# Reworked interleaving of the opening phase: adjacency transposes, first-group matmul steps, block statistics and x loads

A Trainium2 kernel in raw Bass, reviewed for correctness before it was run.

## The reference

~~~python
import numpy as np
import jax
import jax.numpy as jnp
def _softmax(x, axis=-1):
    return jax.nn.softmax(x, axis=axis)
def _gelu(x):
    return jax.nn.gelu(x, approximate=True)
def _silu(x):
    return jax.nn.silu(x)
def _sigmoid(x):
    return jax.nn.sigmoid(x)
def _layernorm(x, axis=-1, eps=1e-05):
    m = jnp.mean(x, axis=axis, keepdims=True)
    v = jnp.var(x, axis=axis, keepdims=True)
    return (x - m) / jnp.sqrt(v + eps)
def _scatter_add(tgt, idx, src, axis=0):
    return tgt.at[idx].add(src)
def _segment_sum(src, seg, n):
    return jax.ops.segment_sum(src, seg, n)
kernel_name = 'mk_adj_preln_d2_adj_r2_9ce8bd'
def setup_inputs(seed: int=0):
    np.random.seed(seed)
    _w = jnp.asarray
    def _rec_inputs():
        import jax
        import jax.numpy as jnp
        _gk = jax.random.key(seed)
        x = 7.22e-05 + 1 * jax.random.normal(jax.random.fold_in(_gk, 1), (2048, 512), jnp.float32)
        _a = jax.random.bernoulli(jax.random.fold_in(_gk, 2), 0.00390625, (2048, 2048))
        _a = jnp.logical_or(_a, jnp.swapaxes(_a, -1, -2))
        _a = jnp.logical_or(_a, jnp.eye(2048, dtype=bool))
        _af = _a.astype(jnp.float32)
        _d = jnp.maximum(_af.sum(-1), 1.0) ** (-0.5)
        _af = _af * _d[..., :, None] * _d[..., None, :]
        adj = _af
        return (x, adj)
    x, adj = _rec_inputs()
    def _L0_gnn_setup():
        import jax, jax.numpy as jnp
        import numpy as np
        N = 4096
        D = 512
        def adjacent_mat(adj):
            adj = adj + jnp.eye(adj.shape[0], dtype=adj.dtype)
            deg = jnp.sum(adj, axis=1)
            dinv = jnp.where(deg > 0, deg ** (-0.5), 0.0).astype(adj.dtype)
            return dinv[:, None] * adj * dinv[None, :]
        key = jax.random.key(seed)
        k1, k2 = jax.random.split(key)
        x = jax.random.normal(k1, (N, D), dtype=jnp.float32)
        Coefficient2 = 1e-08 * jnp.ones((N, N), dtype=jnp.float32)
        A = jax.random.uniform(k2, (N, N), dtype=jnp.float32)
        return {'x': x, 'Coefficient2': Coefficient2, 'A': A}
    _L0_gnn_all = _L0_gnn_setup()
    _L0_gnn_in = {k: v for k, v in _L0_gnn_all.items() if k in ()}
    del _L0_gnn_all
    def _L1_gnn_setup():
        import jax, jax.numpy as jnp
        import numpy as np
        NBITS = 4
        N_NODES = 4096
        IN_F = 512
        OUT_F = 512
        def _act_quant(x, alpha, b):
            n = float(2 ** b - 1)
            xd = x / alpha
            xc = jnp.minimum(xd, 1.0)
            xq = jnp.round(xc * n) / n
            return xq * alpha
        def _weight_quant(w, alpha, b):
            n = float(2 ** b - 1)
            wd = w / alpha
            wc = jnp.clip(wd, -1.0, 1.0)
            wq = jnp.round(jnp.abs(wc) * n) / n * jnp.sign(wc)
            return wq * alpha
        key = jax.random.key(seed)
        k1, k2, k3 = jax.random.split(key, 3)
        stdv = 1.0 / np.sqrt(OUT_F)
        inp = {'input': jax.random.uniform(k1, (N_NODES, IN_F), dtype=jnp.float32), 'adj': jax.random.uniform(k2, (N_NODES, N_NODES), dtype=jnp.float32), 'adj_scaling_factor': jnp.float32(2.0), 'weight': jax.random.uniform(k3, (IN_F, OUT_F), minval=-stdv, maxval=stdv, dtype=jnp.float32), 'wgt_alpha': jnp.float32(3.0), 'act_alpha': jnp.float32(1.0), 'act_alpha2': jnp.float32(1.0)}
        return inp
    _L1_gnn_all = _L1_gnn_setup()
    _L1_gnn_in = {k: v for k, v in _L1_gnn_all.items() if k in ('adj_scaling_factor', 'weight', 'wgt_alpha', 'act_alpha', 'act_alpha2')}
    del _L1_gnn_all
    return {'x': x, 'adj': adj, 'L1_gnn_adj_scaling_factor': _L1_gnn_in['adj_scaling_factor'], 'L1_gnn_weight': _L1_gnn_in['weight'], 'L1_gnn_wgt_alpha': _L1_gnn_in['wgt_alpha'], 'L1_gnn_act_alpha': _L1_gnn_in['act_alpha'], 'L1_gnn_act_alpha2': _L1_gnn_in['act_alpha2']}
def reference(x, adj, L1_gnn_adj_scaling_factor, L1_gnn_weight, L1_gnn_wgt_alpha, L1_gnn_act_alpha, L1_gnn_act_alpha2):
    import jax
    import jax.numpy as jnp
    def _L0_gnn_ref(x, Coefficient2, A):
        import jax, jax.numpy as jnp
        import numpy as np
        N = 4096
        D = 512
        def adjacent_mat(adj):
            adj = adj + jnp.eye(adj.shape[0], dtype=adj.dtype)
            deg = jnp.sum(adj, axis=1)
            dinv = jnp.where(deg > 0, deg ** (-0.5), 0.0).astype(adj.dtype)
            return dinv[:, None] * adj * dinv[None, :]
        A_c = jax.lax.stop_gradient(A)
        adj = adjacent_mat((A_c + A_c.T) * 0.5)
        y = Coefficient2 @ adj
        y = y @ x
        return y
    def _L1_gnn_ref(input, adj, adj_scaling_factor, weight, wgt_alpha, act_alpha, act_alpha2):
        import jax, jax.numpy as jnp
        import numpy as np
        NBITS = 4
        N_NODES = 4096
        IN_F = 512
        OUT_F = 512
        def _act_quant(x, alpha, b):
            n = float(2 ** b - 1)
            xd = x / alpha
            xc = jnp.minimum(xd, 1.0)
            xq = jnp.round(xc * n) / n
            return xq * alpha
        def _weight_quant(w, alpha, b):
            n = float(2 ** b - 1)
            wd = w / alpha
            wc = jnp.clip(wd, -1.0, 1.0)
            wq = jnp.round(jnp.abs(wc) * n) / n * jnp.sign(wc)
            return wq * alpha
        bit = NBITS
        wb = bit - 1
        mean = jax.lax.stop_gradient(jnp.mean(weight))
        std = jax.lax.stop_gradient(jnp.std(weight, ddof=1))
        w_norm = (weight - mean) / std
        weight_q = _weight_quant(w_norm, wgt_alpha, wb)
        x = _act_quant(input, act_alpha, bit)
        wgt_delta = wgt_alpha / (2 ** (bit - 1) - 1)
        act_delta = act_alpha / (2 ** bit - 1)
        support = jnp.matmul(x / act_delta, weight_q / wgt_delta)
        support = support * act_delta * wgt_delta
        support = jax.nn.relu(support)
        support_q = _act_quant(support, act_alpha2, bit)
        support_delta = act_alpha2 / (2 ** bit - 1)
        output = jnp.matmul(adj / adj_scaling_factor, support_q / support_delta)
        return output * adj_scaling_factor * support_delta
    h = jnp.maximum(_layernorm(x, axis=-1), 0.0)
    x = x + _L0_gnn_ref(h, adj, adj)
    h = jnp.maximum(_layernorm(x, axis=-1), 0.0)
    x = x + _L1_gnn_ref(h, adj, L1_gnn_adj_scaling_factor, L1_gnn_weight, L1_gnn_wgt_alpha, L1_gnn_act_alpha, L1_gnn_act_alpha2)
    return x
_drawn_inputs = setup_inputs
def setup_inputs(seed=0):
    import zlib
    import numpy as np
    out = dict(_drawn_inputs(seed))
    spreads = {}
    factors = {}
    for name, (base, spread) in spreads.items():
        noise = np.random.default_rng([zlib.crc32(name.encode()), seed]).standard_normal(out[name].shape)
        drawn = base * np.exp(spread * noise) if base else spread * noise
        out[name] = jnp.asarray(drawn.astype(out[name].dtype))
    for name, factor in factors.items():
        out[name] = (out[name] * factor).astype(out[name].dtype)
    return out
~~~

## The kernel before

This version passed the check below.

~~~python
from contextlib import ExitStack
import concourse.bass as bass
from concourse import mybir
ALU = mybir.AluOpType
ACT = mybir.ActivationFunctionType
AX_X = mybir.AxisListType.X
F32 = mybir.dt.float32
F32R = mybir.dt.float32r
BF16 = mybir.dt.bfloat16
P = 128
GROUP = 4
RING = 2
A_STAGE = 3
STAGE = 4
LN_EPS = 1e-5
ACT_LEVELS = 15.0
WGT_LEVELS = 7.0
ROUND = 12582912.0
FREE = 1
TINY = 2.0 ** -100
def chain_plans(starts):
    plans = {"act": {}, "dve": {}, "pe": {}}
    for j, s in enumerate(starts):
        for eng, parts in (("dve", ((s, 0), (s + 2, 1), (s + 4, 2), (s + 7, 3))),
                           ("act", ((s + 1, 0), (s + 3, 1), (s + 5, 2), (s + 6, 3))),
                           ("pe", ((s + 3, 2), (s + 4, 3)))):
            for k, part in parts:
                plans[eng].setdefault(k, []).append((j, part))
    return plans
def wait_for(eng, sem, value):
    if isinstance(value, int) and value <= 0:
        return
    eng.wait_ge(sem, value)
def gnn_layers_kernel(
    nc: bass.Bass,
    x: bass.AP,
    adj: bass.AP,
    weight: bass.AP,
    params: bass.AP,
    out: bass.AP,
):
    N, D = x.shape
    NB = N // P
    NG = NB // GROUP
    DC = D // P
    GC = GROUP * P
    STEPS = NG * NB
    assert N % (P * GROUP) == 0 and D == 512 and NB == NG * GROUP and DC == GROUP
    u_dram = nc.dram_tensor("u_scratch", [N, D], F32).ap()
    x1_dram = nc.dram_tensor("x1_scratch", [N, D], F32).ap()
    adj_rows = adj.rearrange("(k p) n -> p k n", p=P)
    x_rows = x.rearrange("(k p) d -> p k d", p=P)
    u_rows = u_dram.rearrange("(k p) d -> p k d", p=P)
    x1_rows = x1_dram.rearrange("(k p) d -> p k d", p=P)
    out_rows = out.rearrange("(k p) d -> p k d", p=P)
    w_rows = weight.rearrange("(c p) n -> p c n", p=P)
    plans = chain_plans([1, 3, 5, 8])
    last_plans = chain_plans([1, 3, 5, 7])
    SHELLS = [1, 2, 3, 0]
    PIECES = []
    HELD = []
    for at, t in enumerate(SHELLS):
        PIECES.append((t, t))
        for c in SHELLS[at + 1:]:
            PIECES += [(c, t), (t, c)]
        HELD.append(len(PIECES) - 1)
    FIRST_K = [t * GROUP + r for t in SHELLS for r in range(GROUP)]
    X_BEFORE = {2: 0, 7: 1, 11: 2, 13: 3}
    PE_OPENING = ([("piece", n) for n in range(8)]
                  + [("step", 0), ("piece", 8), ("step", 1), ("piece", 9), ("piece", 10), ("step", 2),
                     ("piece", 11), ("step", 3), ("piece", 12), ("step", 4), ("piece", 13), ("step", 5),
                     ("piece", 14), ("step", 6), ("piece", 15)] + [("step", n) for n in range(7, NB)])
    STATS_AFTER = {3: 0, 9: 1, 12: 2, 14: 3}
    OPENING = []
    for what, n in PE_OPENING:
        if what == "piece":
            OPENING.append((what, n))
            if n in HELD:
                OPENING.append(("degree", HELD.index(n)))
            if n in STATS_AFTER:
                OPENING.append(("stats", STATS_AFTER[n]))
        else:
            if n == 0:
                OPENING.append((what, 0))
            if n + 1 < NB:
                OPENING.append((what, n + 1))
    assert len(PIECES) == NG * NG and NG == 4
    LINKS_CHAINS = 7 * GROUP
    with ExitStack() as ctx:
        def sb(name, shape, dt, where=ctx):
            return where.enter_context(nc.sbuf_tensor(name, shape, dt))
        def pb(name, shape, dt):
            return ctx.enter_context(nc.psum_tensor(name, shape, dt))
        def sem(name):
            return ctx.enter_context(nc.semaphore(name))
        adjT = sb("adjT", [P, NB, N], F32)
        with ExitStack() as left:
            vec = sb("vec", [P, NB, D], F32, left)
        sq_wide = sb("sq_wide", [P, NB, D], F32R)
        with ExitStack() as before_wq:
            ones = sb("ones", [P, P], F32, before_wq)
        wq = sb("wq", [P, DC, D], BF16)
        ident16 = sb("ident16", [P, P], BF16)
        par = sb("par", [P, 4], F32)
        ipar = sb("ipar", [P, 4], F32)
        delta = sb("delta", [P, 4], F32)
        levels = sb("levels", [P, 2], F32)
        kappa = sb("kappa", [P, 1], F32)
        dinv = sb("dinv", [P, NB], F32)
        stats = sb("stats", [P, GROUP, 6], F32)
        mv = sb("mv", [P, GROUP, 2], F32)
        var_ = sb("var_", [P, NB], F32)
        root = sb("root", [P, NB], F32)
        rs = sb("rs", [P, NB], F32)
        newton = sb("newton", [P, NB], F32)
        nbias = sb("nbias", [P, GROUP], F32)
        gscale = sb("gscale", [P, NB], F32)
        gbias = sb("gbias", [P, NB], F32)
        wst = sb("wst", [P, 2 * DC + 2], F32)
        rowpart = sb("rowpart", [P, NG, NB], F32)
        colpart = sb("colpart", [P, NG * NB], F32)
        rowsum = sb("rowsum", [P, NB], F32)
        colsum = sb("colsum", [P, NB], F32)
        deg = sb("deg", [P, NB], F32)
        halves = sb("halves", [P, 4 * RING, D], F32R)
        hi, lo, vhi, vlo = (halves[:, i * RING:(i + 1) * RING, :] for i in range(4))
        hi_wide, lo_wide = (halves[:, i * 2 * RING:(i + 1) * 2 * RING, :] for i in range(2))
        with ExitStack() as early:
            a_stage = sb("a_stage", [P, A_STAGE, GROUP, GC], F32, early)
            ident32 = sb("ident32", [P, P], F32, early)
        rows = sb("rows", [P, GROUP, D], F32)
        h2q = sb("h2q", [P, D], BF16)
        h2qT = sb("h2qT", [P, DC, P], BF16)
        with ExitStack() as first:
            b_stage = sb("b_stage", [P, STAGE, GC], F32, first)
            w_sb = sb("w_sb", [P, DC, D], F32, first)
        sq = sb("sq", [P, NB, D], BF16)
        acc = pb("acc", [P, GROUP, D], F32)
        bank = [pb(f"bank{i}", [P, GC], F32) for i in range(GROUP)]
        sup = bank[0]
        t16 = bank[1][:, :].bitcast(BF16)
        vhi32 = vhi.bitcast(F32)
        def step(phase, q, k):
            return phase * STEPS + q * NB + k
        def held(n):
            r = n % GROUP
            if n < 2 * GROUP:
                return adjT[:, r, 0:GC]
            return a_stage[:, HELD[n // GROUP] % A_STAGE, r, :]
        def slots(phase, q, k):
            n = step(phase, q, k)
            if phase < 2:
                return hi[:, k % RING, :], lo[:, k % RING, :], n - RING + 1
            free = n - 2 * RING + 1
            if isinstance(q, int):
                free = max(free, min(n - RING + 1, 2 * STEPS))
            return hi_wide[:, k % (2 * RING), :], lo_wide[:, k % (2 * RING), :], free
        params_loaded = sem("params_loaded")
        w_loaded = sem("w_loaded")
        x_loaded = [sem(f"x_loaded{i}") for i in range(NG)]
        a_loaded = [sem(f"a_loaded{i}") for i in range(A_STAGE)]
        ident_made = sem("ident_made")
        ident_zeroed = sem("ident_zeroed")
        ones_made = sem("ones_made")
        a_rowsummed = sem("a_rowsummed")
        bank_filled = [sem(f"bank_filled{i}") for i in range(GROUP)]
        bank_drained = [sem(f"bank_drained{i}") for i in range(GROUP)]
        w_stat = sem("w_stat")
        w_total = sem("w_total")
        w_mean = sem("w_mean")
        var_made = sem("var_made")
        root_made = sem("root_made")
        norm_made = sem("norm_made")
        g_made = sem("g_made")
        wq_made = sem("wq_made")
        link_sem = sem("link_sem")
        b_loaded = [sem(f"b_loaded{i}") for i in range(STAGE)]
        b_formed = sem("b_formed")
        hi_made = sem("hi_made")
        lo_made = sem("lo_made")
        vhi_made = sem("vhi_made")
        vlo_made = sem("vlo_made")
        steps_done = sem("steps_done")
        acc_ready = sem("acc_ready")
        acc_drained = sem("acc_drained")
        u_made = sem("u_made")
        u_stored = sem("u_stored")
        u_loaded = [sem(f"u_loaded{i}") for i in range(NG)]
        xr_loaded = [sem(f"xr_loaded{i}") for i in range(GROUP)]
        x1_stored = [sem(f"x1_stored{i}") for i in range(GROUP)]
        x1_loaded = [sem(f"x1_loaded{i}") for i in range(GROUP)]
        out_stored = [sem(f"out_stored{i}") for i in range(GROUP)]
        h2_made = sem("h2_made")
        h2q_made = sem("h2q_made")
        h2qT_ready = sem("h2qT_ready")
        h2qT_made = sem("h2qT_made")
        sup_ready = sem("sup_ready")
        sup_made = sem("sup_made")
        sq_widened_act = sem("sq_widened_act")
        sq_widened_dve = sem("sq_widened_dve")
        sq_made = sem("sq_made")
        root_weights = NG + 1
        root_block = root_weights + 1
        block = ctx.enter_context(nc.Block())
        @block.sync
        def _(sp):
            sp.sem_inc(u_stored, FREE * 16)
            for n, (rg, cg) in enumerate(PIECES):
                if n in X_BEFORE:
                    group_rows = slice(SHELLS[X_BEFORE[n]] * GROUP, (SHELLS[X_BEFORE[n]] + 1) * GROUP)
                    sp.dma_start(vec[:, group_rows, :], x_rows[:, group_rows, :]
                                 ).then_inc(x_loaded[X_BEFORE[n]], 16)
                before = n - A_STAGE
                wait_for(sp, bank_filled[GROUP - 1], before + 1)
                wait_for(sp, a_rowsummed, before + 1)
                if before in HELD:
                    sp.wait_ge(b_formed, GROUP * (HELD.index(before) + 1))
                sp.dma_start(a_stage[:, n % A_STAGE, :, :],
                             adj_rows[:, rg * GROUP:(rg + 1) * GROUP, cg * GC:(cg + 1) * GC]
                             ).then_inc(a_loaded[n % A_STAGE], 16)
            sp.wait_ge(bank_filled[GROUP - 1], len(PIECES) - 1)
            sp.wait_ge(a_rowsummed, len(PIECES) - 1)
            def load_b(q):
                for k in range(NB):
                    sp.wait_ge(hi_made, step(0, q, k) - STAGE + 1)
                    sp.wait_ge(lo_made, step(0, q, k) - STAGE + 1)
                    sp.dma_start(b_stage[:, k % STAGE, :],
                                 adj_rows[:, k, bass.ds(q * GC, GC)]).then_inc(b_loaded[k % STAGE], 16)
                    if k == 7:
                        store_u(q - 1)
            def store_u(q):
                sp.wait_ge(u_made, GROUP * (q + 1))
                sp.dma_start(u_rows[:, bass.ds(q * GROUP, GROUP), :], rows[:, :, :]).then_inc(u_stored, 16)
            with sp.Fori(1, NG) as q:
                load_b(q)
            sp.dma_start(w_sb[:, :, :], w_rows).then_inc(w_loaded, 16)
            for g in range(NG - 1):
                sp.wait_ge(vlo_made, step(0, NG - 1, GROUP * (g + 1)))
                sp.wait_ge(vhi_made, step(0, NG - 1, GROUP * (g + 1)))
                if g == 0:
                    sp.wait_ge(u_stored, 16 * (FREE + NG - 1))
                sp.dma_start(vec[:, g * GROUP:(g + 1) * GROUP, :],
                             u_rows[:, g * GROUP:(g + 1) * GROUP, :]).then_inc(u_loaded[g], 16)
            store_u(NG - 1)
            sp.wait_ge(u_stored, 16 * (FREE + NG))
            sp.wait_ge(vlo_made, STEPS)
            sp.wait_ge(vhi_made, STEPS)
            sp.dma_start(vec[:, NB - GROUP:NB, :], u_rows[:, NB - GROUP:NB, :]).then_inc(u_loaded[NG - 1], 16)
            for j in range(GROUP):
                sp.dma_start(rows[:, j, :], x_rows[:, j, :]).then_inc(xr_loaded[j], 16)
            def store_x1(q):
                for j in range(GROUP):
                    sp.wait_ge(acc_drained, GROUP * (NG + q) + j + 1)
                    sp.dma_start(x1_rows[:, bass.ds(q * GROUP + j, 1), :], rows[:, j:j + 1, :]
                                 ).then_inc(x1_stored[j], 16)
            with sp.Fori(1, NG) as q:
                store_x1(q - 1)
                for j in range(GROUP):
                    sp.wait_ge(sq_made, GROUP * (q - 1) + j + 1)
                    sp.dma_start(rows[:, j:j + 1, :], x_rows[:, bass.ds(q * GROUP + j, 1), :]
                                 ).then_inc(xr_loaded[j], 16)
            store_x1(NG - 1)
            for j in range(GROUP):
                sp.wait_ge(sq_made, GROUP * (NG - 1) + j + 1)
                sp.wait_ge(x1_stored[j], 16 * NG)
                sp.dma_start(rows[:, j, :], x1_rows[:, j, :]).then_inc(x1_loaded[j], 16)
            def store_out(q):
                for j in range(GROUP):
                    sp.wait_ge(acc_drained, GROUP * (2 * NG + q) + j + 1)
                    sp.dma_start(out_rows[:, bass.ds(q * GROUP + j, 1), :], rows[:, j:j + 1, :]
                                 ).then_inc(out_stored[j], 16)
            with sp.Fori(1, NG) as q:
                store_out(q - 1)
                for j in range(GROUP):
                    sp.wait_ge(out_stored[j], 16 * q)
                    sp.dma_start(rows[:, j:j + 1, :], x1_rows[:, bass.ds(q * GROUP + j, 1), :]
                                 ).then_inc(x1_loaded[j], 16)
            store_out(NG - 1)
            for j in range(GROUP):
                sp.wait_ge(out_stored[j], 16 * NG)
        @block.gpsimd
        def _(pool):
            nc.gpsimd.memset(ident32[:, :], 0.0).then_inc(ident_zeroed, 1)
            nc.gpsimd.memset(ident16[:, :], 0.0).then_inc(ident_zeroed, 1)
            nc.gpsimd.memset(ones[:, :], 1.0).then_inc(ones_made, 1)
            pool.wait_ge(ident_zeroed, 2)
            for m in (ident32, ident16):
                nc.gpsimd.affine_select(out=m[:, :], in_=m[:, :], compare_op=ALU.not_equal, fill=1.0,
                                        base=0, pattern=[[-1, P]], channel_multiplier=1
                                        ).then_inc(ident_made, 1)
            def split_step(n, s, k):
                pool.wait_ge(vhi_made, n + 1)
                wait_for(pool, steps_done, n - RING + 1)
                nc.gpsimd.tensor_tensor(vlo[:, s % RING, :], vec[:, k, :], vhi32[:, s % RING, :],
                                        ALU.subtract).then_inc(vlo_made, 1)
            def split_low(phase, q):
                for k in range(NB):
                    split_step(step(phase, q, k), k, k)
            def form_held(shell):
                piece, t = HELD[shell], SHELLS[shell]
                pool.wait_ge(a_loaded[piece % A_STAGE], 16 * (piece // A_STAGE + 1))
                if shell > 1:
                    pool.wait_ge(a_rowsummed, piece + 1)
                    pool.wait_ge(bank_filled[GROUP - 1], piece + 1)
                for kk in range(GROUP):
                    pool.wait_ge(bank_drained[kk], piece if shell < NG - 1 else piece + 1)
                if shell == 1:
                    pool.wait_ge(hi_made, GROUP)
                    pool.wait_ge(lo_made, GROUP)
                for r in range(GROUP):
                    nc.gpsimd.tensor_tensor(held(shell * GROUP + r), a_stage[:, piece % A_STAGE, r, :],
                                            adjT[:, t * GROUP + r, 0:GC], ALU.add).then_inc(b_formed, 1)
            for what, n in OPENING:
                if what == "degree":
                    form_held(n)
                elif what == "step":
                    split_step(n, n, FIRST_K[n])
            with pool.Fori(1, NG) as q:
                split_low(0, q)
            for phase in range(1, 2):
                split_low(phase, 0)
                with pool.Fori(1, NG) as q:
                    split_low(phase, q)
            pool.wait_ge(lo_made, 2 * STEPS)
            for k in range(NB):
                hi_slot, lo_slot, free = slots(2, 0, k)
                pool.wait_ge(hi_made, step(2, 0, k) + 1)
                pool.wait_ge(steps_done, free)
                nc.gpsimd.tensor_tensor(lo_slot, adjT[:, k, 0:GC], hi_slot.bitcast(F32), ALU.subtract
                                        ).then_inc(lo_made, 1)
        @block.scalar
        def _(act):
            act.sem_inc(h2qT_made, FREE)
            act.sem_inc(sup_made, FREE)
            act.dma_start(par[:, :], params[:, :]).then_inc(params_loaded, 16)
            def take_root(count, width):
                act.wait_ge(var_made, count)
                nc.scalar.activation(root[:, 0:width], var_[:, 0:width], ACT.Sqrt).then_inc(root_made, 1)
            def drain_piece(n):
                rg, cg = PIECES[n]
                if n == len(PIECES) - 1:
                    act.wait_ge(lo_made, 2 * GROUP)
                for kk in range(GROUP):
                    kb = cg * GROUP + kk
                    act.wait_ge(bank_filled[kk], n + 1)
                    nc.scalar.activation(adjT[:, kb, rg * GC:(rg + 1) * GC], bank[kk][:, :], ACT.Copy,
                                         accum_out=colpart[:, rg * NB + kb:rg * NB + kb + 1]
                                         ).then_inc(bank_drained[kk], 1)
            def split_first(n):
                wait_for(act, steps_done, n - RING + 1)
                if n % GROUP == 0:
                    act.wait_ge(norm_made, n // GROUP + 1)
                k = FIRST_K[n]
                nc.scalar.activation(vec[:, k, :], vec[:, k, :], ACT.Relu, bias=gbias[:, k:k + 1],
                                     scale=gscale[:, k:k + 1]).then_inc(g_made, 1)
                act.wait_ge(g_made, n + 1)
                nc.scalar.activation(vhi[:, n % RING, :], vec[:, FIRST_K[n], :], ACT.Copy
                                     ).then_inc(vhi_made, 1)
                act.wait_ge(b_formed, n + 1)
                nc.scalar.activation(hi[:, n % RING, :], held(n), ACT.Copy).then_inc(hi_made, 1)
            for what, n in OPENING:
                if what == "piece":
                    drain_piece(n)
                elif what == "degree":
                    take_root(n + 1, 2 * GROUP)
                elif what == "step":
                    split_first(n)
            def split_high(phase, q, k):
                n = step(phase, q, k)
                hi_slot, _, free = slots(phase, q, k)
                wait_for(act, steps_done, free)
                if phase < 2:
                    if phase == 1 and isinstance(q, int) and k % GROUP == 0:
                        act.wait_ge(u_loaded[k // GROUP], 16)
                    nc.scalar.activation(vhi[:, k % RING, :], vec[:, k, :], ACT.Copy).then_inc(vhi_made, 1)
                if phase == 0:
                    act.wait_ge(b_formed, n + 1)
                    piece = b_stage[:, k % STAGE, :]
                else:
                    piece = adjT[:, k, bass.ds(q * GC, GC)]
                nc.scalar.activation(hi_slot, piece, ACT.Copy).then_inc(hi_made, 1)
            def weight_sums(k):
                if k < DC:
                    if k == 0:
                        act.wait_ge(w_loaded, 16)
                    wait_for(act, w_stat, k)
                    nc.scalar.activation(bank[3][:, :], w_sb[:, k, :], ACT.Copy,
                                         accum_out=wst[:, k:k + 1]).then_inc(w_stat, 1)
                elif 6 <= k < 6 + DC:
                    if k == 6:
                        act.wait_ge(w_mean, 1)
                    act.wait_ge(w_stat, DC + k - 6)
                    nc.scalar.activation(bank[3][:, :], w_sb[:, k - 6, :], ACT.Square,
                                         bias=wst[:, 2 * DC:2 * DC + 1],
                                         accum_out=wst[:, DC + k - 6:DC + k - 5]).then_inc(w_stat, 1)
                elif k == 11:
                    take_root(root_weights, 1)
            def widen(k):
                if k == 0:
                    act.wait_ge(vlo_made, 2 * STEPS)
                act.wait_ge(sq_made, k + 1)
                nc.scalar.activation(sq_wide[:, k, :], sq[:, k, :], ACT.Copy).then_inc(sq_widened_act, 1)
            def chain(g, j, part):
                i = g * GROUP + j
                if part == 0:
                    take_root(root_block + i, 1)
                elif part == 1:
                    act.wait_ge(norm_made, NG + 1 + i)
                    act.wait_ge(x1_stored[j], 16 * (g + 1))
                    nc.scalar.activation(rows[:, j, :], rows[:, j, :], ACT.Relu, bias=nbias[:, 0:1],
                                         scale=rs[:, 0:1]).then_inc(h2_made, 1)
                elif part == 2:
                    act.wait_ge(h2qT_ready, i + FREE + 1)
                    act.wait_ge(sup_ready, i + FREE)
                    nc.scalar.activation(h2qT[:, :, :], t16[:, 0:D].rearrange("p (c r) -> p c r", c=DC),
                                         ACT.Copy).then_inc(h2qT_made, 1)
                else:
                    act.wait_ge(sup_ready, i + FREE + 1)
                    nc.scalar.activation(rows[:, j, :], sup[:, :], ACT.Relu, scale=delta[:, 2:3]
                                         ).then_inc(sup_made, 1)
            def group(phase, q, plan, g=None):
                for k in range(NB):
                    if phase == 2 and isinstance(q, int) and k < NB // 2:
                        widen(k)
                    split_high(phase, q, k)
                    if phase == 1 and isinstance(q, int):
                        weight_sums(k)
                    for j, part in plan.get(k, ()):
                        chain(g, j, part)
            with act.Fori(1, NG) as q:
                group(0, q, {})
            group(1, 0, {})
            with act.Fori(1, NG) as q:
                group(1, q, plans["act"], q - 1)
            group(2, 0, last_plans["act"], NG - 1)
            with act.Fori(1, NG) as q:
                group(2, q, {})
        @block.vector
        def _(dve):
            links = [0, 0]
            rounds = [0]
            def link(ins):
                links[1] += 1
                ins.then_inc(link_sem, 1)
                dve.wait_ge(link_sem, rounds[0] + links[0] + links[1])
            def links_close(times, per=None):
                assert per is None or links[1] == per, links
                links[0] += links[1] * times
                links[1] = 0
                rounds[0] = 0
            def rsqrt(width, requests):
                v, y, a = var_[:, 0:width], rs[:, 0:width], newton[:, 0:width]
                dve.wait_ge(root_made, requests)
                link(nc.vector.reciprocal(y, root[:, 0:width]))
                if width == 1:
                    link(nc.vector.scalar_tensor_tensor(out=a, in0=y, scalar=v, in1=y,
                                                        op0=ALU.mult, op1=ALU.mult))
                else:
                    link(nc.vector.tensor_tensor(a, y, v, ALU.mult))
                    link(nc.vector.tensor_tensor(a, a, y, ALU.mult))
                link(nc.vector.tensor_scalar(a, a, -0.5, 1.5, ALU.mult, ALU.add))
                link(nc.vector.tensor_tensor(y, y, a, ALU.mult))
            dve.wait_ge(params_loaded, 16)
            link(nc.vector.reciprocal(ipar[:, :], par[:, :]))
            link(nc.vector.tensor_scalar(delta[:, 0:1], par[:, 2:3], 1.0 / ACT_LEVELS, None, ALU.mult))
            link(nc.vector.tensor_scalar(delta[:, 1:2], par[:, 1:2], 1.0 / WGT_LEVELS, None, ALU.mult))
            link(nc.vector.tensor_tensor(delta[:, 2:3], delta[:, 0:1], delta[:, 1:2], ALU.mult))
            link(nc.vector.tensor_scalar(delta[:, 3:4], par[:, 3:4], 1.0 / ACT_LEVELS, None, ALU.mult))
            link(nc.vector.tensor_tensor(kappa[:, :], par[:, 0:1], ipar[:, 0:1], ALU.mult))
            link(nc.vector.tensor_tensor(kappa[:, :], kappa[:, :], delta[:, 3:4], ALU.mult))
            link(nc.vector.tensor_scalar(levels[:, :], ipar[:, 2:4], ACT_LEVELS, None, ALU.mult))
            links_close(1)
            def sum_piece(n):
                rg, cg = PIECES[n]
                dve.wait_ge(a_loaded[n % A_STAGE], 16 * (n // A_STAGE + 1))
                nc.vector.tensor_reduce(out=rowpart[:, cg, rg * GROUP:(rg + 1) * GROUP],
                                        in_=a_stage[:, n % A_STAGE, :, :], op=ALU.add, axis=AX_X
                                        ).then_inc(a_rowsummed, 1)
            def statistics(shell):
                dve.wait_ge(x_loaded[shell], 16)
                for j in range(GROUP):
                    ins = nc.vector.bn_stats(out=stats[:, j, :], in_=vec[:, SHELLS[shell] * GROUP + j, :])
                link(ins)
                for j in range(GROUP):
                    ins = nc.vector.bn_aggr(out=mv[:, j, :], in_=stats[:, j, :])
                link(ins)
                link(nc.vector.tensor_scalar(var_[:, 0:GROUP], mv[:, :, 1], LN_EPS, None, ALU.add))
            def degrees(shell):
                blocks = slice(SHELLS[shell] * GROUP, (SHELLS[shell] + 1) * GROUP)
                deg_t = deg[:, blocks]
                dve.wait_ge(a_rowsummed, HELD[shell] + 1)
                for b in range(GROUP):
                    dve.wait_ge(bank_drained[b], HELD[shell] + 1)
                link(nc.vector.tensor_reduce(out=rowsum[:, blocks], in_=rowpart[:, :, blocks]
                                             .rearrange("p c b -> p b c"), op=ALU.add, axis=AX_X))
                link(nc.vector.tensor_reduce(out=colsum[:, blocks],
                                             in_=colpart[:, :].rearrange("p (c b) -> p b c", c=NG)[:, blocks, :],
                                             op=ALU.add, axis=AX_X))
                link(nc.vector.tensor_tensor(deg_t, rowsum[:, blocks], colsum[:, blocks], ALU.add))
                link(nc.vector.tensor_scalar(deg_t, deg_t, 0.5, 1.0, ALU.mult, ALU.add))
                nc.vector.tensor_scalar(var_[:, GROUP:2 * GROUP], deg_t, TINY, None, ALU.max
                                        ).then_inc(var_made, 1)
                rsqrt(2 * GROUP, shell + 1)
                link(nc.vector.scalar_tensor_tensor(out=dinv[:, blocks], in0=deg_t, scalar=0.0,
                                                    in1=rs[:, GROUP:2 * GROUP], op0=ALU.is_gt, op1=ALU.mult))
                link(nc.vector.tensor_tensor(gscale[:, blocks], rs[:, 0:GROUP], dinv[:, blocks], ALU.mult))
                nc.vector.scalar_tensor_tensor(out=gbias[:, blocks], in0=mv[:, :, 0], scalar=-1.0,
                                               in1=gscale[:, blocks], op0=ALU.mult, op1=ALU.mult
                                               ).then_inc(norm_made, 1)
            def split_first(n):
                dve.wait_ge(hi_made, n + 1)
                wait_for(dve, steps_done, n - RING + 1)
                nc.vector.tensor_tensor(lo[:, n % RING, :], held(n), hi[:, n % RING, :].bitcast(F32),
                                        ALU.subtract).then_inc(lo_made, 1)
            for what, n in OPENING:
                if what == "piece":
                    for m in ([n] if n < 9 else [9, 10] if n == 9 else [n + 1] if n + 1 < len(PIECES) else []):
                        sum_piece(m)
                elif what == "degree":
                    degrees(n)
                elif what == "stats":
                    statistics(n)
                else:
                    split_first(n)
            links_close(1)
            def weights(k):
                mean, total, wf = wst[:, 2 * DC:2 * DC + 1], wst[:, 2 * DC + 1:2 * DC + 2], w_sb[:, :, :]
                if k == 5:
                    dve.wait_ge(w_total, 1)
                    link(nc.vector.tensor_reduce(out=total, in_=bank[0][:, 0:DC], op=ALU.add, axis=AX_X))
                    nc.vector.tensor_scalar(mean, total, -1.0 / (D * D), None, ALU.mult
                                            ).then_inc(w_mean, 1)
                elif k == 11:
                    dve.wait_ge(w_total, 2)
                    link(nc.vector.tensor_reduce(out=total, in_=bank[0][:, DC:2 * DC], op=ALU.add, axis=AX_X))
                    nc.vector.tensor_scalar(var_[:, 0:1], total, 1.0 / (D * D - 1), None, ALU.mult
                                            ).then_inc(var_made, 1)
                elif k == 12:
                    rsqrt(1, root_weights)
                    link(nc.vector.tensor_scalar(wf, wf, mean, rs[:, 0:1], ALU.add, ALU.mult))
                elif k == 13:
                    link(nc.vector.tensor_scalar(wf, wf, ipar[:, 1:2], 1.0, ALU.mult, ALU.min))
                elif k == 14:
                    link(nc.vector.tensor_scalar(wf, wf, -1.0, WGT_LEVELS, ALU.max, ALU.mult))
                elif k == 15:
                    nc.vector.tensor_scalar(wq[:, :, :], wf, ROUND, -ROUND, ALU.add, ALU.add
                                            ).then_inc(wq_made, 1)
            def form_b(q, k):
                dve.wait_ge(b_loaded[k % STAGE], 16 * ((q - 1) * (NB // STAGE) + k // STAGE + 1))
                nc.vector.tensor_tensor(b_stage[:, k % STAGE, :], b_stage[:, k % STAGE, :],
                                        adjT[:, k, bass.ds(q * GC, GC)], ALU.add).then_inc(b_formed, 1)
            def split_low(phase, q, k):
                hi_slot, lo_slot, free = slots(phase, q, k)
                piece = b_stage[:, k % STAGE, :] if phase == 0 else adjT[:, k, bass.ds(q * GC, GC)]
                dve.wait_ge(hi_made, step(phase, q, k) + 1)
                wait_for(dve, steps_done, free)
                nc.vector.tensor_tensor(lo_slot, piece, hi_slot.bitcast(F32), ALU.subtract
                                        ).then_inc(lo_made, 1)
            def wait_bank(phase, q, b):
                if b < GROUP - 1:
                    dve.wait_ge(acc_ready, (GROUP - 1) * (phase * NG + q) + b + 1)
                else:
                    dve.wait_ge(steps_done, step(phase, q, NB))
            def drain(phase, q):
                for b in range(GROUP):
                    wait_bank(phase, q, b)
                    if phase == 0:
                        if b == 0:
                            dve.wait_ge(u_stored, 16 * (q + FREE))
                        nc.vector.scalar_tensor_tensor(
                            out=rows[:, b:b + 1, :], in0=acc[:, b:b + 1, :], scalar=0.5,
                            in1=vec[:, bass.ds(q * GROUP + b, 1), :],
                            op0=ALU.mult, op1=ALU.add).then_inc(acc_drained, 1)
                    elif phase == 1:
                        dve.wait_ge(xr_loaded[b], 16 * (q + 1))
                        nc.vector.tensor_tensor(rows[:, b, :], rows[:, b, :], acc[:, b, :], ALU.add
                                                ).then_inc(acc_drained, 1)
                    else:
                        dve.wait_ge(x1_loaded[b], 16 * (q + 1))
                        nc.vector.scalar_tensor_tensor(
                            out=rows[:, b, :], in0=acc[:, b, :], scalar=kappa[:, 0:1], in1=rows[:, b, :],
                            op0=ALU.mult, op1=ALU.add).then_inc(acc_drained, 1)
            def scale_u(q):
                for b in range(GROUP):
                    dve.wait_ge(acc_drained, GROUP * q + b + 1)
                    nc.vector.tensor_scalar(rows[:, b, :], rows[:, b, :], dinv[:, bass.ds(q * GROUP + b, 1)],
                                            None, ALU.mult).then_inc(u_made, 1)
            def quantise(tile, inverse, result):
                link(nc.vector.tensor_scalar(tile, tile, inverse, ACT_LEVELS, ALU.mult, ALU.min))
                return nc.vector.tensor_scalar(result, tile, ROUND, -ROUND, ALU.add, ALU.add)
            def chain(g, j, part):
                i = g * GROUP + j
                if part == 0:
                    dve.wait_ge(acc_drained, NG * GROUP + i + 1)
                    nc.vector.bn_stats(out=stats[:, 0, :], in_=rows[:, j, :])
                    dve.drain()
                    link(nc.vector.bn_aggr(out=mv[:, 0, :], in_=stats[:, 0, :]))
                    nc.vector.tensor_scalar(var_[:, 0:1], mv[:, 0, 1:2], LN_EPS, None, ALU.add
                                            ).then_inc(var_made, 1)
                elif part == 1:
                    rsqrt(1, root_block + i)
                    nc.vector.scalar_tensor_tensor(out=nbias[:, 0:1], in0=mv[:, 0, 0:1], scalar=-1.0,
                                                   in1=rs[:, 0:1], op0=ALU.mult, op1=ALU.mult
                                                   ).then_inc(norm_made, 1)
                elif part == 2:
                    dve.wait_ge(h2_made, i + 1)
                    dve.wait_ge(h2qT_ready, i + FREE)
                    quantise(rows[:, j, :], levels[:, 0:1], h2q[:, :]).then_inc(h2q_made, 1)
                else:
                    dve.wait_ge(sup_made, i + FREE + 1)
                    quantise(rows[:, j:j + 1, :], levels[:, 1:2], sq[:, bass.ds(i, 1), :]
                             ).then_inc(sq_made, 1)
            def group(phase, q, drained, plan, g=None):
                rounds[0] = 0 if isinstance(q, int) or not plan else (q - 1) * LINKS_CHAINS
                for k in range(0, NB, 2):
                    if phase == 0:
                        form_b(q, k)
                        form_b(q, k + 1)
                    own_low = phase < 2 or not isinstance(q, int)
                    if phase == 2 and not own_low:
                        widen(k)
                    if own_low:
                        split_low(phase, q, k)
                    if k == 0 and drained:
                        drain(*drained)
                    for j, part in plan.get(k, ()):
                        chain(g, j, part)
                    if phase == 1 and isinstance(q, int):
                        weights(k)
                    if own_low:
                        split_low(phase, q, k + 1)
                    if phase == 1 and isinstance(q, int):
                        weights(k + 1)
                    if k == 0 and drained and drained[0] == 0:
                        scale_u(drained[1])
                    for j, part in plan.get(k + 1, ()):
                        chain(g, j, part)
            def widen(k):
                if k == 4:
                    dve.wait_ge(vlo_made, 2 * STEPS)
                    dve.wait_ge(vhi_made, 2 * STEPS)
                for b in {4: range(8, 12), 10: (12,), 12: (13,), 14: (14,)}.get(k, ()):
                    widen_block(b)
            def widen_block(b):
                dve.wait_ge(sq_made, b + 1)
                nc.vector.tensor_copy(sq_wide[:, b, :], sq[:, b, :]).then_inc(sq_widened_dve, 1)
            with dve.Fori(1, NG) as q:
                group(0, q, (0, q - 1), {})
            group(1, 0, (0, NG - 1), {})
            links_close(1)
            with dve.Fori(1, NG) as q:
                group(1, q, (1, q - 1), plans["dve"], q - 1)
            links_close(NG - 1, LINKS_CHAINS)
            group(2, 0, (1, NG - 1), last_plans["dve"], NG - 1)
            links_close(1, LINKS_CHAINS)
            widen_block(NB - 1)
            dve.wait_ge(lo_made, 2 * STEPS + NB)
            with dve.Fori(1, NG) as q:
                group(2, q, (2, q - 1), {})
            drain(2, NG - 1)
        @block.tensor
        def _(pe):
            pe.sem_inc(h2qT_ready, FREE)
            pe.sem_inc(sup_ready, FREE)
            pe.wait_ge(ones_made, 1)
            pe.wait_ge(ident_made, 2)
            def transpose_piece(n):
                pe.wait_ge(a_loaded[n % A_STAGE], 16 * (n // A_STAGE + 1))
                for kk in range(GROUP):
                    wait_for(pe, bank_drained[kk], n)
                    for r in range(GROUP):
                        ins = nc.tensor.transpose(bank[kk][:, r * P:(r + 1) * P],
                                                  a_stage[:, n % A_STAGE, r, kk * P:(kk + 1) * P],
                                                  ident32[:, :])
                    ins.then_inc(bank_filled[kk], 1)
            def mm_step(phase, q, k):
                n = step(phase, q, k)
                hi_slot, lo_slot, _ = slots(phase, q, k)
                pe.wait_ge(hi_made, n + 1)
                if phase < 2:
                    pe.wait_ge(vhi_made, n + 1)
                    pe.wait_ge(vlo_made, n + 1)
                    moving = vhi[:, k % RING, :]
                else:
                    if isinstance(q, int):
                        if k < NB // 2:
                            pe.wait_ge(sq_widened_act, k + 1)
                        else:
                            pe.wait_ge(sq_widened_dve, k - NB // 2 + 1)
                    moving = sq_wide[:, k, :]
                pe.wait_ge(lo_made, n + 1)
                first, last = k == 0, k == NB - 1
                for b in range(GROUP):
                    hi_b, lo_b = hi_slot[:, b * P:(b + 1) * P], lo_slot[:, b * P:(b + 1) * P]
                    if first:
                        wait_for(pe, acc_drained, GROUP * (phase * NG + q - 1) + b + 1)
                    nc.tensor.matmul(acc[:, b, :], hi_b, moving, start=first, stop=False)
                    if phase < 2:
                        nc.tensor.matmul(acc[:, b, :], hi_b, vlo[:, k % RING, :], start=False, stop=False)
                    ins = nc.tensor.matmul(acc[:, b, :], lo_b, moving, start=False, stop=last)
                    if b == GROUP - 1:
                        ins.then_inc(steps_done, 1)
                    elif last:
                        ins.then_inc(acc_ready, 1)
            def chain(i, part):
                if part == 2:
                    pe.wait_ge(h2q_made, i + 1)
                    pe.wait_ge(h2qT_made, i + FREE)
                    for c in range(DC):
                        ins = nc.tensor.transpose(t16[:, c * P:(c + 1) * P], h2q[:, c * P:(c + 1) * P],
                                                  ident16[:, :])
                    ins.then_inc(h2qT_ready, 1)
                elif part == 3:
                    pe.wait_ge(h2qT_made, i + FREE + 1)
                    pe.wait_ge(sup_made, i + FREE)
                    for c in range(DC):
                        ins = nc.tensor.matmul(sup[:, :], h2qT[:, c, :], wq[:, c, :],
                                               start=c == 0, stop=c == DC - 1)
                    ins.then_inc(sup_ready, 1)
            def group(phase, q, plan, g=None):
                for k in range(NB):
                    mm_step(phase, q, k)
                    if phase == 1 and isinstance(q, int) and k in (3, 9):
                        total_weights(1 + k // 6)
                    for j, part in plan.get(k, ()):
                        chain(g * GROUP + j, part)
            def total_weights(count):
                cols = slice((count - 1) * DC, count * DC)
                pe.wait_ge(w_stat, count * DC)
                nc.tensor.matmul(bank[0][:, cols], ones[:, :], wst[:, cols], start=True, stop=True
                                 ).then_inc(w_total, 1)
            for what, n in PE_OPENING:
                if what == "piece":
                    transpose_piece(n)
                elif what == "step":
                    mm_step(0, 0, n)
            with pe.Fori(1, NG) as q:
                group(0, q, {})
            group(1, 0, {})
            pe.wait_ge(wq_made, 1)
            with pe.Fori(1, NG) as q:
                group(1, q, plans["pe"], q - 1)
            group(2, 0, last_plans["pe"], NG - 1)
            with pe.Fori(1, NG) as q:
                group(2, q, {})
_OUTS = [((2048, 512), "float32")]
def kernel(**inputs):
    import numpy as _np
    import concourse.bacc as _bacc
    from concourse import mybir as _mybir
    from concourse.bass_utils import run_bass_kernel_spmd as _run
    def scalar(name):
        return _np.asarray(inputs[name]).reshape(1, 1)
    params = _np.ascontiguousarray(_np.broadcast_to(_np.concatenate(
        [scalar("L1_gnn_adj_scaling_factor"), scalar("L1_gnn_wgt_alpha"), scalar("L1_gnn_act_alpha"),
         scalar("L1_gnn_act_alpha2")], axis=1), (P, 4)))
    given = {"x": inputs["x"], "adj": inputs["adj"], "weight": inputs["L1_gnn_weight"], "params": params}
    nc = _bacc.Bacc("TRN2", target_bir_lowering=False, num_devices=1)
    arrays, args = {}, []
    for name, a in given.items():
        a = _np.ascontiguousarray(a)
        arrays[f"in_{name}_dram"] = a
        args.append(nc.dram_tensor(f"in_{name}_dram", a.shape, _mybir.dt.from_np(a.dtype), kind="ExternalInput").ap())
    for i, (shape, dtype) in enumerate(_OUTS):
        dt = _mybir.dt.from_np(_np.dtype(dtype))
        args.append(nc.dram_tensor(f"out_{i}_dram", shape, dt, kind="ExternalOutput").ap())
    gnn_layers_kernel(nc, *args)
    r = _run(nc, [arrays], core_ids=[0])
    return r.results[0]["out_0_dram"]
~~~

## The change

The opening phase transposes sixteen adjacency pieces on the tensor engine while the first output group's matmul steps already run on blocks whose degrees are known. The change makes the interleaving more regular. From piece 8 on, one matmul step precedes each piece, with one step left out at piece 12. The scalar, vector and pool engines keep running their share of each step one ahead of the tensor engine. The layer-norm statistics of later shells are tied to step shares instead of pieces, and the second x load moves one piece later.

~~~diff
--- before.py
+++ after.py
@@ -64,27 +64,24 @@
         for c in SHELLS[at + 1:]:
             PIECES += [(c, t), (t, c)]
         HELD.append(len(PIECES) - 1)
     FIRST_K = [t * GROUP + r for t in SHELLS for r in range(GROUP)]
-    X_BEFORE = {2: 0, 7: 1, 11: 2, 13: 3}
-    PE_OPENING = ([("piece", n) for n in range(8)]
-                  + [("step", 0), ("piece", 8), ("step", 1), ("piece", 9), ("piece", 10), ("step", 2),
-                     ("piece", 11), ("step", 3), ("piece", 12), ("step", 4), ("piece", 13), ("step", 5),
-                     ("piece", 14), ("step", 6), ("piece", 15)] + [("step", n) for n in range(7, NB)])
-    STATS_AFTER = {3: 0, 9: 1, 12: 2, 14: 3}
+    X_BEFORE = {2: 0, 8: 1, 11: 2, 13: 3}
+    PE_OPENING = [("piece", n) for n in range(8)]
+    for n in range(8, len(PIECES)):
+        if n != 12:
+            PE_OPENING.append(("step", n - 8 if n < 12 else n - 9))
+        PE_OPENING.append(("piece", n))
+    PE_OPENING += [("step", n) for n in range(7, NB)]
+    STATS_AFTER = {("piece", 3): 0, ("step", 1): 1, ("step", 5): 2, ("step", 7): 3}
     OPENING = []
     for what, n in PE_OPENING:
-        if what == "piece":
-            OPENING.append((what, n))
-            if n in HELD:
+        for share in [("piece", n)] if what == "piece" else [(what, m) for m in ([0, 1] if n == 0 else [n + 1]) if m < NB]:
+            OPENING.append(share)
+            if share[0] == "piece" and n in HELD:
                 OPENING.append(("degree", HELD.index(n)))
-            if n in STATS_AFTER:
-                OPENING.append(("stats", STATS_AFTER[n]))
-        else:
-            if n == 0:
-                OPENING.append((what, 0))
-            if n + 1 < NB:
-                OPENING.append((what, n + 1))
+            if share in STATS_AFTER:
+                OPENING.append(("stats", STATS_AFTER[share]))
     assert len(PIECES) == NG * NG and NG == 4
     LINKS_CHAINS = 7 * GROUP
     with ExitStack() as ctx:
         def sb(name, shape, dt, where=ctx):
~~~

## The check

The check is the build for the chip, then a run in the instruction-level simulator with its race detector on. The run must end, and the outputs must be finite and agree with the reference within bounds. The ways it can end:

A. it passes
B. a data race: two accesses to the same memory (SBUF, PSUM or DRAM) that nothing orders, a PSUM bank conflict among them
C. a semaphore race: a wait that different increments can meet, or an increment or clear that is not ordered with a wait and can change what the wait sees
D. deadlock or hang: instructions wait on each other for ever, whether the build finds the cycle, the simulator stops, or the run times out
E. NaN or inf turns up in an output or on the way
F. wrong values: finite, but they differ from the reference by more than the check allows
G. a read of memory that was never written or still holds another tile's data, or an access out of bounds
H. the build refuses the kernel: no space, an operand or instruction that the hardware rules do not allow, or a check of the builder such as low-precision accumulation
I. the chip stops the program with an error

## The review, before the run

**Expanded lists.** `HELD` is [6, 11, 14, 15]. The new `PE_OPENING` is p0–p7, s0, p8, s1, p9, s2, p10, s3, p11, p12, s4, p13, s5, p14, s6, p15, s7–s15.

`OPENING` places shares 0 and 1 at PE step 0, and share n+1 at PE step n. ACT, DVE and Pool therefore walk: p0–p3, stats 0, p4–p6, degree 0, p7, st0, st1, stats 1, p8, st2, p9, st3, p10, **st4, p11, degree 1**, p12, st5, stats 2, and so on. In the old list, st4 came after p11 and degree 1.

**Least trusted place: share 4 ahead of piece 11.** Step 4 uses `FIRST_K[4]` = 8, the first block of shell 1. That shell's degree needs every piece of its row and column group, and the last of these is piece 11.

- ACT at st4: `steps_done` ≥ 3 is met by PE steps 0–2. Then `act.wait_ge(norm_made, n // GROUP + 1)` asks for 2. Only `degrees(0)` has incremented `norm_made`, so it stands at 1. No `sem_inc` presets it, and the only other increment is in the later DVE `chain`.
- DVE at st4: `dve.wait_ge(hi_made, n + 1)` asks for 5, but ACT has made only 4. `degrees(1)`, which would supply the second `norm_made`, lies behind this wait in DVE's own stream. It would also need `bank_drained[b]` ≥ 12, and ACT drains piece 11 only after st4.
- Pool at st4: `pool.wait_ge(vhi_made, n + 1)` asks for 5, with 4 made. `form_held(1)` comes later in Pool's stream, yet ACT's st4 also needs `act.wait_ge(b_formed, n + 1)` = 5, with 4 formed.
- PE: step 3 and the transposes of piece 11 can run. Piece 12 then waits for `bank_drained[0]` ≥ 12, which never comes.
- SP: load 13 can issue. Load 14 waits for `b_formed` ≥ 8.

ACT waits on DVE, while DVE and Pool wait on ACT. Each waited-for increment sits behind the blocked instruction in its producer's in-order stream, so no timing escapes the cycle. With a step left out at piece 12, PE's own order is right (s4 after p11). The shares run one step ahead, so the gap needed to fall one piece earlier.

**Checked up to that point and safe.**
- Loads 8–11 reuse the three `a_stage` slots only after `bank_filled[GROUP - 1]` and `a_rowsummed`. Load 9, over held piece 6, also waits for `b_formed` ≥ 4.
- `x_loaded[1]` is now issued at n = 8, before that iteration's waits and after load 7. Stats 1 follows st1 and waits for it, so there is no cycle here.
- Stats 1 rewrites `mv` and `var_`. The earlier DVE read of `mv` in `degrees(0)` is ordered through `norm_made` → ACT → `hi_made` → DVE `split_first(0)`. ACT's read of `var_` is covered by the `root_made` wait.
- Shares 2 and 3 need `steps_done` ≥ 1 and ≥ 2. PE runs s0 before p8 and s1 before p9, so both are met.
- Row sums: p9 sums 9 and 10, and p10 sums 11. The loads they need depend on PE pieces 7 and 8, on earlier sums and, for load 9, on `b_formed` ≥ 4.
- PSUM: `transpose_piece` waits for `bank_drained[kk]` ≥ n before writing, and ACT waits for `bank_filled`. `acc` has banks of its own.

**Later order, not reached.** st7 precedes p15, so the `lo_made` ≥ 8 wait in `drain_piece(15)` would be satisfiable. st8 follows degree 2, and st12 follows degree 3. Only the shell 0 to shell 1 boundary is wrong.

Shapes, dtypes, allocations and numerics are unchanged, so the build's operand and space checks have nothing new to reject. No output is written before the stall.

A 2%, B 1%, C 1%, D 94%, E 0%, F 1%, G 0%, H 1%, I 0%.

Forecast: D.

## The result

The version deadlocked.

~~~text
DeadlockException: Deadlock detected!
simulate(): machine quiescent with 50 timeline(s) still parked — deadlock:
  core 0 I-1000: parked on DeviceAcquire { device: Engine { engine: Activation, component: WAIT_STAGE }, role: OTHER, parts: DeviceParts { mask: 65535, mode: 0 } }
  core 0 I-1002: parked on DeviceAcquire { device: Engine { engine: Activation, component: WAIT_STAGE }, role: OTHER, parts: DeviceParts { mask: 65535, mode: 0 } }
  core 0 I-1004: parked on DeviceAcquire { device: Engine { engine: Activation, component: WAIT_STAGE }, role: OTHER, parts: DeviceParts { mask: 65535, mode: 0 } }
  core 0 I-1006: parked on DeviceAcquire { device: Engine { engine: Activation, component: WAIT_STAGE }, role: OTHER, parts: DeviceParts { mask: 65535, mode: 0 } }
  core 0 I-1008: parked on DeviceAcquire { device: Engine { engine: Activation, component: WAIT_STAGE }, role: OTHER, parts: DeviceParts { mask: 65535, mode: 0 } }
  core 0 I-1010: parked on DeviceAcquire { device: Engine { engine: Activation, component: ISSUE_QUEUE }, role: OTHER, parts: DeviceParts { mask: 65535, mode: 0 } }
  core 0 I-1010: parked on DeviceAcquire { device: Engine { engine: Activation, component: SEQ }, role: OTHER, parts: DeviceParts { mask: 65535, mode: 0 } }
  core 0 I-1907: parked on SemWait { wait: SyncWait { sync_type: semaphore, id: 135, ant_name: Some("hi_made"), wait_mode: sem_ge_imm, wait_value: Some(5), wait_reg: None }, receive_overhead_ns: 11 }
  core 0 I-3574: parked on DeviceAcquire { device: Engine { engine: PE, component: WAIT_STAGE }, role: OTHER, parts: DeviceParts { mask: 65535, mode: 0 } }
  core 0 I-3574: parked on SemWait { wait: SyncWait { sync_type: semaphore, id: 117, ant_name: Some("bank_drained0"), wait_mode: sem_ge_imm, wait_value: Some(12), wait_reg: None }, receive_overhead_ns: 29 }
  core 0 I-3575: parked on DeviceAcquire { device: Engine { engine: PE, component: WAIT_STAGE }, role: OTHER, parts: DeviceParts { mask: 65535, mode: 0 } }
  core 0 I-3576: parked on DeviceAcquire { device: Engine { engine: PE, component: WAIT_STAGE }, role: OTHER, parts: DeviceParts { mask: 65535, mode: 0 } }
  core 0 I-3577: parked on DeviceAcquire { device: Engine { engine: PE, component: WAIT_STAGE }, role: OTHER, parts: DeviceParts { mask: 65535, mode: 0 } }
  core 0 I-3579: parked on DeviceAcquire { device: Engine { engine: PE, component: WAIT_STAGE }, role: OTHER, parts: DeviceParts { mask: 65535, mode: 0 } }
  core 0 I-3580: parked on DeviceAcquire { device: Engine { engine: PE, component: WAIT_STAGE }, role: OTHER, parts: DeviceParts { mask: 65535, mode: 0 } }
[cut]
~~~

## The repair

A later version passed the same check. Against the failing version:

~~~diff
--- before.py
+++ after.py
@@ -68,8 +68,8 @@
     X_BEFORE = {2: 0, 8: 1, 11: 2, 13: 3}
     PE_OPENING = [("piece", n) for n in range(8)]
     for n in range(8, len(PIECES)):
-        if n != 12:
-            PE_OPENING.append(("step", n - 8 if n < 12 else n - 9))
+        if n != 11:
+            PE_OPENING.append(("step", n - 8 if n < 11 else n - 9))
         PE_OPENING.append(("piece", n))
     PE_OPENING += [("step", n) for n in range(7, NB)]
     STATS_AFTER = {("piece", 3): 0, ("step", 1): 1, ("step", 5): 2, ("step", 7): 3}
@@ -293,25 +293,31 @@
             def split_low(phase, q):
                 for k in range(NB):
                     split_step(step(phase, q, k), k, k)
-            def form_held(shell):
-                piece, t = HELD[shell], SHELLS[shell]
-                pool.wait_ge(a_loaded[piece % A_STAGE], 16 * (piece // A_STAGE + 1))
-                if shell > 1:
-                    pool.wait_ge(a_rowsummed, piece + 1)
-                    pool.wait_ge(bank_filled[GROUP - 1], piece + 1)
-                for kk in range(GROUP):
-                    pool.wait_ge(bank_drained[kk], piece if shell < NG - 1 else piece + 1)
+            def form_held(n):
+                shell, r = n // GROUP, n % GROUP
+                piece = HELD[shell]
+                if r == 0:
+                    pool.wait_ge(a_loaded[piece % A_STAGE], 16 * (piece // A_STAGE + 1))
+                    if shell > 1:
+                        pool.wait_ge(a_rowsummed, piece + 1)
+                        pool.wait_ge(bank_filled[GROUP - 1], piece + 1)
+                    for kk in range(GROUP):
+                        pool.wait_ge(bank_drained[kk], piece if shell < NG - 1 else piece + 1)
                 if shell == 1:
-                    pool.wait_ge(hi_made, GROUP)
-                    pool.wait_ge(lo_made, GROUP)
-                for r in range(GROUP):
-                    nc.gpsimd.tensor_tensor(held(shell * GROUP + r), a_stage[:, piece % A_STAGE, r, :],
-                                            adjT[:, t * GROUP + r, 0:GC], ALU.add).then_inc(b_formed, 1)
+                    pool.wait_ge(hi_made, r + 1)
+                    pool.wait_ge(lo_made, r + 1)
+                nc.gpsimd.tensor_tensor(held(n), a_stage[:, piece % A_STAGE, r, :],
+                                        adjT[:, FIRST_K[n], 0:GC], ALU.add).then_inc(b_formed, 1)
             for what, n in OPENING:
-                if what == "degree":
-                    form_held(n)
+                if what == "degree" and n < 2:
+                    for r in range(GROUP):
+                        form_held(n * GROUP + r)
                 elif what == "step":
                     split_step(n, n, FIRST_K[n])
+                    if n == 2 * GROUP - 1:
+                        form_held(n + 1)
+                    if 2 * GROUP - 1 <= n < NB - 2:
+                        form_held(n + 2)
             with pool.Fori(1, NG) as q:
                 split_low(0, q)
             for phase in range(1, 2):
~~~

## Which parts matter

Each of these was run through the same check:

- only the part of the repair at lines 71 to 72 (from `if n != 12:`) of the failing version: passed the check
- only the part of the repair at lines 296 to 315 (from `def form_held(shell):`) of the failing version: deadlocked, as before

## Why

**The lines.** The fault is the opening list:

`if n != 12:`
`PE_OPENING.append(("step", n - 8 if n < 12 else n - 9))`

These put PE step 3 before piece 11 and leave out a step at piece 12. PE runs p10, s3, p11, p12, s4, so its own step 4 does come after piece 11.

The other engines walk `OPENING`, where each PE step n yields share n + 1 (`[n + 1]`). Their order is therefore p10, st4, p11, degree 1. Step 4 is the first step of shell 1, since `FIRST_K[4]` is 8. That shell's degrees are complete only at `HELD[1]` = 11.

**The cycle, in code order.**
- ACT stands in `split_first(4)` at `act.wait_ge(norm_made, n // GROUP + 1)`, which asks for 2. Its later entries are `drain_piece(11)` and `take_root(2, ...)`.
- DVE has run `degrees(0)`, so `norm_made` is 1. DVE stands in `split_first(4)` at `dve.wait_ge(hi_made, n + 1)`, which asks for 5. `degrees(1)`, the next holder of a `norm_made` increment, comes after it.
- The fifth `hi_made` is issued by ACT in the same `split_first(4)`, after the `norm_made` wait. So ACT waits for DVE and DVE waits for ACT.

A second knot lies beneath the first. `degrees(1)` needs `bank_drained[b]` ≥ 12 and the second `root_made`. ACT supplies both only after st4, so reordering DVE alone would not free the machine (not run).

**The message.**
- The wait on `hi_made` for 5 matches shares 0 to 3 having made 4. PE also waits for that value, but only in `mm_step(0, 0, 4)`, and PE is parked earlier. The wait is therefore DVE's.
- PE's wait on `bank_drained0` for 12 is `wait_for(pe, bank_drained[kk], n)` at piece 12. ACT has drained pieces 0 to 10, which is 11 increments.
- The parked Activation entries are queued behind a wait that falls in the cut part of the listing. That this wait is `norm_made` for 2 is read from the code.

**The repair.** Changing the skipped piece to 11 gives PE s2, p10, p11, s3, p12, s4. Only step 3 moves. The shares become p10, p11, degree 1, st4.

ACT now drains piece 11 and takes the root before it waits for the second `norm_made`. DVE runs `degrees(1)` before it waits for the fifth `hi_made`. Pool runs its adds for shell 1 before it waits for the fifth `vhi_made`. Each increment of this cycle now stands ahead of the wait that needs it. This part of the repair is a cure by order; it drops or weakens no wait.

The run of lines 71 to 72 alone passed, so that part suffices. The `form_held` rewrite on Pool, run alone, deadlocked as before. It spreads the held additions of shells 2 and 3 over later steps, lets the first rows of shell 1 wait for fewer `hi_made` and `lo_made`, and has nothing to do with this fault.

**Not in the fault.** No printed run takes back the moved `X_BEFORE` entry or the new `STATS_AFTER` keys. The repaired version keeps both and passed, so neither needed to change.

## On a chip

By the code the cycle lies in in-order engine streams and fixed semaphore counts, so the same program would stall on a chip too; no chip run is shown. The Trainium skill's "Debugging Trainium Hangs" page lists an unsatisfiable set of semaphore waits as a cause of hangs, and such an execute ends in a timeout.

## The review in hindsight

The review was right. The deciding step was to expand both lists and read off "**st4, p11, degree 1**", then place ACT's `norm_made` wait and DVE's `hi_made` wait against the increments that come after them. It also predicted the visible waits, 5 on `hi_made` and 12 on `bank_drained[0]` at piece 12. Its remark that "the gap needed to fall one piece earlier" is the part of the repair that passed alone.

One clarification: it lists Pool's `b_formed` edge beside the real cycle, while its summary rightly has Pool wait on ACT. Inside `split_first(4)`, ACT issues `vhi_made` before it waits for `b_formed`. If `norm_made` had reached 2, Pool could have passed its share and gone on to `form_held(1)`, which asks for only 11 on `bank_drained`. That edge closes no cycle of its own (not run); Pool is only held up by ACT.

## What to carry to other kernels

When one list drives several engines at different offsets, expand it for each engine, because an order that is safe on the engine it is written for can be wrong on one that runs a step ahead. At each boundary where a wait's value steps up, here the first step of a shell, check that every increment it needs stands earlier in its producer's stream than any wait on what the waiter issues only after that wait, directly or through another engine. When a repair changes several places, run the parts alone: here one shifted index cured the deadlock and the larger rewrite did not.
